# A change to a kernel

A Trainium2 kernel in raw Bass. Each change is traced through the code before it is run; then its result is given, and at the end why.

## The inputs

From the reference program:

~~~python
kernel_name = 'mk_gnn_preln_d1_gnn_r8_d8cb73'
_drawn_inputs = setup_inputs
def setup_inputs(seed: int=0):
    np.random.seed(seed)
    _w = jnp.asarray
    def _rec_inputs():
        import jax
        import jax.numpy as jnp
        _gk = jax.random.key(seed)
        x = -0.0001006 + 1 * jax.random.normal(jax.random.fold_in(_gk, 1), (12500, 48), jnp.float32)
        src = jax.random.randint(jax.random.fold_in(_gk, 2), (400000,), 0, 12500, jnp.int32)
        dst = jnp.minimum((12500 * jax.random.uniform(jax.random.fold_in(_gk, 3), (400000,)) ** 2.0).astype(jnp.int32), 99999)
        _o = jnp.argsort(dst, stable=True)
        src = src[_o]
        dst = dst[_o]
        edge_attr_32 = 0.000189758 + 1.00013 * jax.random.normal(jax.random.fold_in(_gk, 11), (400000, 32), jnp.float32)
        return (x, src, dst, edge_attr_32)
    x, src, dst, edge_attr_32 = _rec_inputs()
    def _L0_gnn_setup():
        import jax, jax.numpy as jnp
        import numpy as np
        N_NODES = 12500
        key = jax.random.key(seed)
        k1, k2, k3, k4, k5, k6 = jax.random.split(key, 6)
        node_dim, edge_dim, hidden = (48, 32, 128)
        E = 200000
        x = jax.random.normal(k1, (N_NODES, node_dim), dtype=jnp.float32)
        edge_index = jax.random.randint(k2, (2, E), 0, N_NODES, dtype=jnp.int64)
        edge_attr = jax.random.normal(k3, (E, edge_dim), dtype=jnp.float32)
        in_dim = 2 * node_dim + edge_dim
        s1 = 1.0 / np.sqrt(in_dim)
        s2 = 1.0 / np.sqrt(hidden)
        W1 = jax.random.uniform(k4, (in_dim, hidden), minval=-s1, maxval=s1, dtype=jnp.float32)
        b1 = jax.random.uniform(k5, (hidden,), minval=-s1, maxval=s1, dtype=jnp.float32)
        W2 = jax.random.uniform(k6, (hidden, node_dim), minval=-s2, maxval=s2, dtype=jnp.float32)
        b2 = jnp.zeros((node_dim,), dtype=jnp.float32)
        return {'x': x, 'edge_index': edge_index, 'edge_attr': edge_attr, 'W1': W1, 'b1': b1, 'W2': W2, 'b2': b2}
    _L0_gnn_all = _L0_gnn_setup()
    _L0_gnn_in = {k: v for k, v in _L0_gnn_all.items() if k in ('W1', 'b1', 'W2', 'b2')}
    del _L0_gnn_all
    return {'x': x, 'src': src, 'dst': dst, 'edge_attr_32': edge_attr_32, 'L0_gnn_W1': _L0_gnn_in['W1'], 'L0_gnn_b1': _L0_gnn_in['b1'], 'L0_gnn_W2': _L0_gnn_in['W2'], 'L0_gnn_b2': _L0_gnn_in['b2']}
def setup_inputs(seed=0):
    import zlib
    import numpy as np
    out = dict(_drawn_inputs(seed))
    spreads = {'L0_gnn_b2': (0.0, 0.1)}
    factors = {}
    for name, (base, spread) in spreads.items():
        noise = np.random.default_rng([zlib.crc32(name.encode()), seed]).standard_normal(out[name].shape)
        drawn = base * np.exp(spread * noise) if base else spread * noise
        out[name] = jnp.asarray(drawn.astype(out[name].dtype))
    for name, factor in factors.items():
        out[name] = (out[name] * factor).astype(out[name].dtype)
    return out
~~~

## The kernel

This version passes the check below. Parts that the changes do not touch are left out, as marked.

~~~python
from contextlib import ExitStack
import concourse.bass as bass
from concourse import mybir
F32 = mybir.dt.float32
I32 = mybir.dt.int32
F32R = mybir.dt.float32r
ALU = mybir.AluOpType
ACT = mybir.ActivationFunctionType
AX = mybir.AxisListType
ds = bass.ds
P = 128
BANK = 512
TILES = 4
SLOTS = 4
WIN = 48
EPS = 1e-5
PAD_NODE = 64
PERIOD = 8
BLOCKS = 10
PARTS = 10
RUN_COLS = 5
HT_SLOTS = 4
EARLY = 14
EARLY_A = 36
# ... lines 25 to 31 stand in the diff
    e_cols = TILES * P
    groups = n_tiles // TILES
    true_tiles = n_tiles - 3
    n_edges = true_tiles * P
    cycles = (groups + 1 - EARLY - LEAD) // (PERIOD + 1)
    items = cycles - 1
    fetched = LEAD + cycles * PERIOD
    early_tiles = EARLY * TILES
    p_cols = items * e_cols // P
    span = BLOCKS * P
    split = 2 * feat
    runs = TILES * PARTS // RUN_COLS
# ... lines 44 to 46 left out
    padded = node_tiles * P
    chunk_tiles, units = 14, 7
    chunks = node_tiles // chunk_tiles
    e_row = 64
    k_rows = e_row + edge_feat
# ... lines 52 to 60 stand in the diff
    assert chunks * chunk_tiles == node_tiles and chunk_tiles == 2 * units
# ... lines 62 to 70 stand in the diff
    ctx = ExitStack()
    with ctx:
        def sb(name, shape, dt=F32):
            return ctx.enter_context(nc.sbuf_tensor(name, shape, dt))
        def sem(name):
            return ctx.enter_context(nc.semaphore(name))
        nodes = sb("nodes", [P, padded])
        src_sb = sb("src_sb", [P, n_tiles], I32)
        dst_sb = sb("dst_sb", [P, n_tiles], I32)
        dst_rel = sb("dst_rel", [P, n_tiles])
        gath = sb("gath", [P, SLOTS, TILES, hidden])
        lhs = sb("lhs", [k_rows, SLOTS, e_cols])
# ... lines 83 to 90 stand in the diff
        work = sb("work", [P, node_tiles * feat])
        h_tab = sb("h_tab", [P, BLOCKS * PARTS, 2 * feat], F32R)
        h_tmp = sb("h_tmp", [P, 2, chunk_tiles, feat])
        p_hot_sb = sb("p_hot", [P, 2 * BLOCKS * P], F32R)
# ... lines 95 to 101 stand in the diff
        part_from = sb("part_from", [P, PARTS + 1])
# ... lines 103 to 109 left out
        b2_bc = sb("b2_bc", [P, feat])
        ident = sb("ident", [P, P])
        ones_row = sb("ones_row", [1, P])
        ones_col = sb("ones_col", [P, 1])
        iota_gen = sb("iota_gen", [P, gen_cols])
# ... lines 115 to 125 stand in the diff
        gen_msg = sb("gen_msg", [P, feat])
        out_sb = nodes[0:feat, 0:n_nodes]
        half_stage = chunk_tiles * 2 * hidden
        ab_stage = nodes[:, 0:2 * half_stage].rearrange("p (b j t h) -> p b j t h", b=2, j=chunk_tiles, t=2)
# ... lines 130 to 148 left out
        at = 0
# ... lines 150 to 162 left out
        inside = dst_sb[:].bitcast(F32)
        gen_z = gath[:, 0, 0, :]
        gen_b = gath[:, 1, 0, :]
        gen_a = gath[:, 2, 0, :]
        gen_zt = gath[:, 3, 0, :]
        ps = ctx.enter_context(nc.psum_tensor("ps", [P, 8, BANK], F32))
        ps_ab = ps[:, 0:4, :].rearrange("p s (j w) -> p s j w", j=2)
        ps_ht = ps[0:2 * feat, 4:6, 0:2 * P]
        ps_z = ps[:, 0:2, :]
        ps_sum = ps[:, 2, 0:2 * WIN]
# ... lines 173 to 179 stand in the diff
        key_iota_ps = ps[:, 7, WIN:WIN + BLOCKS]
        stores = ((0, 3), (3, 7))
        store_of = [k for k, (u0, u1) in enumerate(stores) for _ in range(u0, u1)]
        x_first, x_second, x_rest = sem("x_first"), sem("x_second"), sem("x_rest")
        x_tail, xt_in, pads_zero = sem("x_tail"), sem("xt_in"), sem("pads_zero")
        w_in, we_in, w2_in = sem("w_in"), sem("we_in"), sem("w2_in")
        dst_in, dst_nat_in, src_in = sem("dst_in"), sem("dst_nat_in"), sem("src_in")
        dst_float, dst_row_stored = sem("dst_float"), sem("dst_row_stored")
# ... lines 188 to 202 stand in the diff
        dst_loaded = [sem(f"dst_loaded{u}") for u in range(SLOTS)]
        z_ready, z_added, r_ready = sem("z_ready"), sem("z_added"), sem("r_ready")
# ... lines 205 to 210 stand in the diff
        key_step, key_stored = sem("key_step"), sem("key_stored")
# ... lines 212 to 215 left out
        p_picked, p_h_ready, p_turned, p_lhs_ready = sem("p_picked"), sem("p_h_ready"), sem("p_turned"), sem("p_lhs_ready")
        p_dst_hot, p_dst_hot_t, p_z_ready, p_r_ready = sem("p_dst_hot"), sem("p_dst_hot_t"), sem("p_z_ready"), sem("p_r_ready")
        p_b2_ready, p_summed, p_copied = sem("p_b2_ready"), sem("p_summed"), sem("p_copied")
        p_folded, p_out_added = sem("p_folded"), sem("p_out_added")
        early_in, early_step, early_var = sem("early_in"), sem("early_step"), sem("early_var")
        early_rows = [sem(f"early_rows{q}") for q in range(5)]
# ... lines 222 to 229 stand in the diff
            if k < LEAD:
# ... lines 231 to 243 left out
        def _(sp):
# ... lines 245 to 278 left out
            for c in range(chunks):
# ... lines 280 to 286 left out
                    sp.dma_start(dst_row, dst_nat).then_inc(dst_row_stored, 16)
# ... lines 288 to 297 stand in the diff
                    sp.wait_ge(dst_row_stored, 16)
                    sp.wait_ge(ones_ready, 4)
                    for k in range(SLOTS):
                        load_edges(k, 0, True)
                if c == 5:
                    sp.wait_ge(key_stored, 16)
                    sp.wait_ge(h_ready, chunks)
                    load_key(0, 0, True)
            def load_a(k, it):
                g, u = group_of(k, it), k % SLOTS
                base = sp.value_load(base_i[0:1, ds(g, 1)], min_val=0, max_val=n_nodes - WIN)
                sp.dma_start(rhs[0:WIN, u, :], a_table[ds(base, WIN), :]).then_inc(loaded[u], 16)
            def store_front(k):
                part = slice(k * front_piece, (k + 1) * front_piece)
                if k == 0:
                    sp.wait_ge(settled_ready, 1)
                    sp.wait_ge(out_added, fetched - late)
# ... lines 315 to 321 stand in the diff
                if not first:
                    sp.wait_ge(p_z_ready, place)
                sp.dma_start(p_dst_bc, dst_flat[:, ds(g * e_cols, e_cols)].partition_broadcast(WIN)).then_inc(p_dst_in, 16)
                sp.dma_start(p_lhs[feat:e_row, :], edge_t[0:edge_feat // 2, ds(g * e_cols, e_cols)]).then_inc(p_loaded, 16)
                sp.dma_start(p_lhs[e_row + WIN:P, :], edge_t[edge_feat // 2:edge_feat, ds(g * e_cols, e_cols)]
                             ).then_inc(p_loaded, 16)
                base = sp.value_load(base_i[0:1, ds(g, 1)], min_val=0, max_val=n_nodes - WIN)
                sp.dma_start(rhs_p[e_row:e_row + WIN, :], a_table[ds(base, WIN), :]).then_inc(p_loaded, 16)
            def cycle(c, it, first=False, final=False, more=True):
                for j in range(PERIOD):
                    k = LEAD + c * PERIOD + j
# ... lines 333 to 340 stand in the diff
                        load_tail(p_group(c - 1, it), place_p(c - 1, it))
# ... lines 342 to 349 stand in the diff
            cycle(1, 0)
# ... lines 351 to 354 left out
            with sp.Fori(0, cycles - 4 - EARLY) as it:
# ... lines 356 to 361 stand in the diff
                sp.wait_ge(out_added, fetched)
                sp.wait_ge(p_out_added, items + EARLY)
                def load_tile(t):
                    sp.dma_start(gen_idx[:, 0:1], src_t[:, ds(t, 1)], allow_slow_non_contiguous=True).then_inc(g_idx_in, 16)
                    sp.dma_start(gen_idx[:, 1:2], dst_t[:, ds(t, 1)], allow_slow_non_contiguous=True).then_inc(g_idx_in, 16)
                    sp.dma_start(lhs[e_row:k_rows, 1, 0:P], edge_t[:, ds(t * P, P)]).then_inc(g_e_in, 16)
                load_tile(0)
                with sp.Fori(1, true_tiles) as t:
                    sp.wait_ge(g_acc, t * rounds)
                    sp.sem_inc(waited)
                    load_tile(t)
                sp.wait_ge(g_acc, true_tiles * rounds)
# ... lines 374 to 388 stand in the diff
            nc.gpsimd.memset(ident[:], 0.0).then_inc(ident_zero, 1)
            pool.wait_ge(ident_zero, 1)
            nc.gpsimd.affine_select(out=ident[:], in_=ident[:], compare_op=ALU.not_equal, fill=1.0, base=0,
                                    pattern=[[-1, P]], channel_multiplier=1).then_inc(ident_ready, 1)
            nc.gpsimd.memset(ones_row[:], 1.0).then_inc(ones_ready, 1)
            nc.gpsimd.memset(ones_col[:], 1.0).then_inc(ones_ready, 1)
            nc.gpsimd.memset(lhs[0:e_row, :, :], 0.0).then_inc(ones_ready, 1)
            nc.gpsimd.memset(rhs[0:e_row, :, :], 0.0).then_inc(ones_ready, 1)
            nc.gpsimd.iota(iota_gen[:], [[1, gen_cols]], base=0, channel_multiplier=0,
                           allow_small_or_imprecise_dtypes=True).then_inc(iota_ready, 1)
            nc.gpsimd.iota(gen_off[:], [[gen_cols, gen_k]], base=0, channel_multiplier=0,
                           allow_small_or_imprecise_dtypes=True).then_inc(iota_ready, 1)
            nc.gpsimd.iota(iota_part[:], [[0, 1]], base=0, channel_multiplier=1,
# ... lines 402 to 408 stand in the diff
                for t in range(count):
# ... lines 410 to 424 stand in the diff
                    pool.wait_ge(early_ready, 1)
                gather_group(k, 0)
            with pool.Fori(0, cycles) as it:
                for k in range(LEAD, LEAD + PERIOD):
                    gather_group(k, it)
            pool.wait_ge(flag_ready, 1)
            outside = pool.value_load(flag[0:1, 0:1], min_val=0, max_val=n_edges)
# ... lines 432 to 443 stand in the diff
        def _(act):
# ... lines 445 to 451 left out
            def take_ht(n):
# ... lines 453 to 455 left out
                nc.scalar.copy(h_t[0:2 * feat, n % HT_SLOTS, :], ps_ht[:, n % 2, :]).then_inc(ht_ready, 1)
# ... lines 457 to 464 stand in the diff
            root(0)
            act.wait_ge(w_in, 80)
            nc.scalar.copy(w_ab[:, 0, :, :], w_raw[:]).then_inc(w_hi_ready, 1)
            keep_hi(0)
            take_ht(0)
            for c in range(chunks):
                for u in range(units):
                    if u == 1 and c + 1 < chunks:
                        root(c + 1)
                    if u == 3 and c + 1 < chunks:
                        keep_hi(c + 1)
# ... lines 476 to 499 stand in the diff
                nc.scalar.copy(idx[:, u, :], src_sb[:, ds(g * TILES, TILES)]).then_inc(idx_ready, 1)
            def weigh_b2(k, it):
                s, u = it * PERIOD + k, k % SLOTS
                act.wait_ge(hott_ready, s + 1)
# ... lines 504 to 512 stand in the diff
                z = gath[:, u, :, :]
                nc.scalar.activation(z, z, ACT.Relu).then_inc(r_ready, 1)
            def pick(r, c, it):
                n, t, q = c + it, r // 2, r % 2
                act.wait_ge(p_run_done, n * runs + r + 1)
# ... lines 518 to 521 left out
                for j in range(RUN_COLS):
                    m = nc.scalar.activation(
                        p_sel[:, t % 2, RUN_COLS * q + j, :], ps_run[:, r % 2, j * split:(j + 1) * split], ACT.Copy,
                        scale=p_mask[:, RUN_COLS * q + j, t:t + 1])
# ... lines 526 to 530 left out
            def keep_early_hi(c, it):
                if c:
                    act.wait_ge(p_turned, place_e(c - 1, it) + 1)
                    act.wait_ge(early_lo, c + it)
                else:
                    act.wait_ge(early_ready, 2)
                nc.scalar.copy(early_pair[:, :, 0, :], early_h[:, ds(it * TILES + c * TILES, TILES), :]).then_inc(early_hi, 1)
            def rectify_tail(place, first=False):
# ... lines 539 to 545 stand in the diff
            def cycle(c, it, first=False, final=False):
# ... lines 547 to 597 left out
        def _(dve):
# ... lines 599 to 631 left out
            def early_stats(q):
# ... lines 633 to 642 left out
                nc.vector.tensor_tensor(sq, xc, xc, ALU.mult).then_inc(early_step, 1)
                dve.wait_ge(early_step, 4 * q + 3)
                nc.vector.tensor_reduce(early_stat[:, 1, part], sq, AX.X, ALU.add).then_inc(early_step, 1)
                dve.wait_ge(early_step, 4 * q + 4)
                nc.vector.tensor_scalar(early_stat[:, 2, part], early_stat[:, 1, part], 1.0 / feat, EPS, ALU.mult, ALU.add
                                        ).then_inc(early_var, 1)
            nc.vector.memset(w_raw[:], 0.0).then_inc(pads_zero, 1)
# ... lines 650 to 661 stand in the diff
            dve.wait_ge(w_hi_ready, 1)
            nc.vector.tensor_tensor(w_ab[:, 1, :, :], w_raw[:], w_ab[:, 0, :, :].bitcast(F32), ALU.subtract
# ... lines 664 to 687 left out
            def find_rel():
# ... lines 689 to 693 left out
                nc.vector.tensor_tensor(
                    dst_rel[:].rearrange("p (g t) -> p g t", t=TILES), dst_sb[:].rearrange("p (g t) -> p g t", t=TILES),
                    base_bc.unsqueeze(2).to_broadcast([P, groups, TILES]), ALU.subtract).then_inc(rel_ready, 1)
            asides = {2: find_bases, 3: float_dst, 4: split_keys, 5: lambda: early_stats(0)}
            for c in range(2, chunks):
                stats(c, c - 1, asides.get(c))
# ... lines 700 to 714 stand in the diff
            dve.wait_ge(settled_step, 1)
            nc.vector.tensor_scalar(late_min[:, 1:2], late_min[:, 0:1], float(front), None, ALU.is_ge
                                    ).then_inc(settled_step, 1)
# ... lines 718 to 736 stand in the diff
            def make_hot(k, it):
                s, g, u = it * PERIOD + k, group_of(k, it), k % SLOTS
                if k >= SLOTS:
                    dve.wait_ge(summed, s - SLOTS + 1)
                nc.vector.tensor_tensor(
                    onehot[:, u, :, :], iota_ps.unsqueeze(1).to_broadcast([P, TILES, WIN]),
                    dst_rel[:, ds(g * TILES, TILES)].unsqueeze(2).to_broadcast([P, TILES, WIN]),
                    ALU.is_equal).then_inc(hot_ready, 1)
# ... lines 745 to 840 left out
            def cycle(c, it, first=False, final=False, more=True):
                for j in range(PERIOD):
# ... lines 843 to 863 left out
                    if j == 6 and not final:
                        sum_picked(1, c, it)
                    if j == 7 and more:
# ... lines 867 to 872 stand in the diff
# ... lines 873 to 913 left out
            for k in range(fetched, fetched + 3):
# ... lines 915 to 920 left out
                if k == fetched:
                    copy_sums_tail(place_p(items - 1, 0))
            add_out(fetched - 1, 0, place_p(items - 1, 0))
            outside = dve.value_load(flag[0:1, 0:1], min_val=0, max_val=n_edges)
# ... lines 925 to 930 stand in the diff
                                                   ALU.is_lt, ALU.mult).then_inc(g_step, 1)
                    dve.wait_ge(g_step, 6 * t + 2)
                    nc.vector.tensor_scalar(gen_dst[:, 0:1], gen_dst[:, 1:2], -1.0, 1.0, ALU.mult, ALU.add
                                            ).then_inc(g_step, 1)
                    dve.wait_ge(g_step, 6 * t + 3)
                    nc.vector.scalar_tensor_tensor(gen_dst[:, 1:2], gen_idx[:, 1:2], 1.0, gen_dst[:, 0:1],
                                                   ALU.add, ALU.mult).then_inc(g_step, 1)
# ... lines 938 to 964 left out
        def _(pe):
# ... lines 966 to 974 left out
            def products(n):
# ... lines 976 to 978 left out
                for j in range(2):
                    for w in range(2):
                        mm = nc.tensor.matmul(ps_ab[:, n % 4, j, :],
                                              h_t[:, n % HT_SLOTS, j * P:(j + 1) * P],
                                              w_ab[:, w, :, :].rearrange("p t h -> p (t h)"), start=(w == 0), stop=(w == 1))
                mm.then_inc(prod_ready, 1)
# ... lines 985 to 988 left out
            for n in range(chunks * units):
                products(n)
# ... lines 991 to 998 stand in the diff
            def make_z(k, it):
                s, u = it * PERIOD + k, k % SLOTS
                pe.wait_ge(hott_ready, s + 1)
                for t in range(TILES):
                    mm = nc.tensor.matmul(ps_z[:, k % 2, t * P:(t + 1) * P], lhs[:, u, t * P:(t + 1) * P],
                                          rhs[:, u, :], start=True, stop=True)
                mm.then_inc(z_ready, 1)
            def make_sums(k, it):
                s, u = it * PERIOD + k, k % SLOTS
                pe.wait_ge(r_ready, s + 1)
                for t in range(TILES):
                    mm = nc.tensor.matmul(ps_sum[:, k % 2 * WIN:(k % 2 + 1) * WIN], gath[:, u, t, :], onehot[:, u, t, :],
                                          start=(t == 0), stop=(t == TILES - 1))
                mm.then_inc(summed, 1)
# ... lines 1013 to 1020 stand in the diff
                    pe.wait_ge(p_picked, n * runs + r - 1)
                for i in range(BLOCKS):
                    first = i + RUN_COLS * BLOCKS * q
                    mm = nc.tensor.matmul(
# ... lines 1025 to 1027 left out
                mm.then_inc(p_run_done, 1)
# ... lines 1029 to 1042 left out
            def make_z_tail(place):
                pe.wait_ge(p_lhs_ready, place + 1)
                for t in range(TILES):
                    mm = nc.tensor.matmul(ps_p[:, t * P:(t + 1) * P], p_lhs[:, t * P:(t + 1) * P], rhs_p[:],
                                          start=True, stop=True)
                mm.then_inc(p_z_ready, 1)
            def make_sums_tail(place):
                pe.wait_ge(p_r_ready, place + 1)
                pe.wait_ge(p_dst_hot, place + 1)
                for t in range(TILES):
                    mm = nc.tensor.matmul(ps_sum_p, p_r[:, t, :], p_onehot[:, t, :], start=(t == 0), stop=(t == TILES - 1))
                mm.then_inc(p_summed, 1)
            def fold_tail(place):
# ... lines 1056 to 1063 stand in the diff
                    k = LEAD + c * PERIOD + j
# ... lines 1065 to 1074 left out
                    if j == 7 and not first:
# ... lines 1076 to 1081 stand in the diff
                        fold(k - 3, it)
                    if j == 0 and c > 1:
# ... lines 1084 to 1092 stand in the diff
            make_z(2, 0)
# ... lines 1094 to 1103 left out
            for k in range(fetched, fetched + 3):
# ... lines 1105 to 1107 left out
                if k % 2 == 0:
# ... lines 1109 to 1114 stand in the diff
                pe.wait_ge(p_out_added, items + EARLY)
                with pe.Fori(0, true_tiles) as t:
# ... lines 1117 to 1126 left out
                    with pe.Fori(0, rounds) as r:
                        pe.wait_ge(g_hot, t * rounds + r + 1)
                        for k in range(gen_k):
                            mm = nc.tensor.matmul(ps[0:feat, 3 + k, 0:gen_cols], gen_msg[:], gen_oh[:, k, :].bitcast(F32),
                                                  start=True, stop=True)
# ... lines 1132 to 1137 stand in the diff
    x = np.asarray(x)
    n, main = x.shape[0], x.shape[0] // P * P
    short = -len(src) % (TILES * P)
    src = np.concatenate([np.asarray(src), np.zeros(short, np.int32)])
    dst = np.concatenate([np.asarray(dst), np.full(short, n + PAD_NODE, np.int32)])
    edge = np.concatenate([np.asarray(edge), np.zeros((short, edge.shape[1]), np.float32)])
# ... lines 1144 to 1150 stand in the diff
    import numpy as np
# ... lines 1152 to 1156 left out
    for name, a in zip(_INS, given):
        arrays[f"in_{name}"] = a
        args.append(nc.dram_tensor(f"in_{name}", a.shape, mybir.dt.from_np(a.dtype), kind="ExternalInput").ap())
# ... lines 1160 to 1163 stand in the diff
~~~

## The check

Each version is built for the chip and then run in the instruction-level simulator with its race detector on. The run must end, and the outputs must be finite and agree with the reference within bounds. A version can fail by a data race, a semaphore race, a deadlock, NaN or inf, wrong values, a read of memory that it has not written, or a refusal by the build. The simulator fills memory that was never written with NaN and refuses most reads of bytes that still belong to an earlier tile.

## Change 1, to the kernel above

~~~diff
--- before.py
+++ after.py
@@ -25,7 +25,8 @@
 EARLY_B = 20
 LEAD = 4
 def gnn(nc, x_rows, x_main, x_last, x_t, src_t, src_p, dst_t, dst_n, edge_t, w1, b1, w2, b2, out_t):
-    feat, n_nodes = x_t.shape
+    blocks, feat, block_cols = x_t.shape
+    n_nodes = blocks * block_cols
     edge_feat, edge_cols = edge_t.shape
     hidden = w1.shape[1]
     n_tiles = edge_cols // P
@@ -52,9 +53,9 @@
     h_rows = 2 * feat + 1
     late = 16
     late_groups = late + 2
-    front = n_nodes * 95 // 100
-    pieces = 5
-    piece, front_piece = n_nodes // pieces, front // pieces
+    front_blocks, front_pieces, pieces = blocks - 1, 4, 5
+    front = front_blocks * block_cols
+    piece, front_piece = blocks // pieces, front_blocks // front_pieces
     gen_cols, gen_k = 500, 5
     rounds = n_nodes // (gen_cols * gen_k)
     assert hidden == P and 0 < last < P and feat == WIN and k_rows <= P
@@ -62,9 +63,8 @@
     assert groups * e_cols == edge_cols and EARLY + LEAD + cycles * (PERIOD + 1) == groups + 1 and cycles > EARLY + 5
     assert BLOCKS * PARTS >= node_tiles and RUN_COLS * split <= BANK and runs == PERIOD
     assert PERIOD == 2 * SLOTS and LEAD == SLOTS and early_tiles == EARLY_A + EARLY_B
-    assert rounds * gen_cols * gen_k == n_nodes and piece * pieces == n_nodes and front_piece * pieces == front
-    a_table = nc.dram_tensor("a_table", [padded, hidden], F32).ap()
-    b_table = nc.dram_tensor("b_table", [padded, hidden], F32).ap()
+    assert rounds * gen_cols * gen_k == n_nodes and piece * pieces == blocks and front_piece * front_pieces == front_blocks
+    ab_table = nc.dram_tensor("ab_table", [2 * padded, hidden], F32).ap()
     dst_row = nc.dram_tensor("dst_row", [P, n_tiles], F32).ap()
     key_row = nc.dram_tensor("key_row", [P, p_cols], F32).ap()
     base_row = nc.dram_tensor("base_row", [1, groups], F32).ap()
@@ -83,8 +83,8 @@
         rhs = sb("rhs", [k_rows, SLOTS, hidden])
         onehot = sb("onehot", [P, SLOTS, TILES, WIN])
         deg = sb("deg", [WIN, SLOTS])
-        b2_deg = sb("b2_deg", [e_row + WIN, 2, feat])
-        pair_ident = sb("pair_ident", [e_row + WIN, 2 * WIN])
+        deg_diag = sb("deg_diag", [WIN, 2, 2 * WIN], F32R)
+        b2_two = sb("b2_two", [P, 2, feat], F32R)
         sums = sb("sums", [P, 2 * WIN])
         sums_p = sb("sums_p", [P, WIN])
         idx = sb("idx", [P, SLOTS, TILES], I32)
@@ -95,7 +95,7 @@
         early_pair = sb("early_pair", [P, TILES, 2, feat], F32R)
         p_h = sb("p_h", [P, TILES, 2, feat], F32R)
         rhs_p = sb("rhs_p", [P, hidden])
-        p_b2_deg = sb("p_b2_deg", [P, feat])
+        p_deg_diag = sb("p_deg_diag", [P, WIN], F32R)
         p_deg = sb("p_deg", [P, 1])
         key_sb = sb("key_sb", [P, 3, p_cols])
         key_iota = sb("key_iota", [P, BLOCKS])
@@ -115,11 +115,13 @@
         iota_part = sb("iota_part", [P, 1])
         base_f = sb("base_f", [1, groups])
         base_i = sb("base_i", [1, groups], I32)
-        covered = sb("covered", [P, 1])
+        covered = sb("covered", [P, 4])
+        cov_total = sb("cov_total", [1, 1])
         flag = sb("flag", [1, 1], I32)
         late_min = sb("late_min", [1, 2])
         settled = sb("settled", [1, 1], I32)
         gen_idx = sb("gen_idx", [P, 2], I32)
+        gen_row = sb("gen_row", [P, 2], I32)
         gen_dst = sb("gen_dst", [P, 2])
         gen_rel = sb("gen_rel", [P, gen_k])
         gen_off = sb("gen_off", [P, gen_k])
@@ -173,7 +175,7 @@
         ps_out = ps[0:feat, 3, 0:2 * WIN]
         ps_sum_p = ps[:, 2, 2 * WIN:3 * WIN]
         ps_out_p = ps[0:feat, 3, 2 * WIN:3 * WIN]
-        ps_cov = ps[0:1, 4, 0:1]
+        ps_cov = ps[0:1, 4, 0:4]
         ps_run = ps[:, 4:6, 0:RUN_COLS * split]
         ps_p = ps[:, 6, :]
         iota_ps = ps[:, 7, 0:WIN]
@@ -188,15 +190,15 @@
         tail_zero, ident_zero, ident_ready = sem("tail_zero"), sem("ident_zero"), sem("ident_ready")
         ones_ready, iota_ready, iota_copied = sem("ones_ready"), sem("iota_ready"), sem("iota_copied")
         base_ready, base_stored, base_spread = sem("base_ready"), sem("base_stored"), sem("base_spread")
-        rel_ready, pair_zero, pair_ready = sem("rel_ready"), sem("pair_zero"), sem("pair_ready")
+        rel_ready, src_doubled = sem("rel_ready"), sem("src_doubled")
+        b2_hi_ready, b2_lo_ready, cov_added = sem("b2_hi_ready"), sem("b2_lo_ready"), sem("cov_added")
         first_ready, inside_step = sem("first_ready"), sem("inside_step")
         cov_summed, flag_ready = sem("cov_summed"), sem("flag_ready")
         settled_step, settled_ready = sem("settled_step"), sem("settled_ready")
         stat_step, var_ready, std_ready, rstd_ready = sem("stat_step"), sem("var_ready"), sem("std_ready"), sem("rstd_ready")
         h_ready, h_turned, ht_ready = sem("h_ready"), sem("h_turned"), sem("ht_ready")
         prod_ready, ab_ready = sem("prod_ready"), sem("ab_ready")
-        b_stored = [[sem(f"b_stored{k}_{b}") for b in range(2)] for k in range(len(stores))]
-        a_stored = [[sem(f"a_stored{k}_{b}") for b in range(2)] for k in range(len(stores))]
+        ab_stored = [[sem(f"ab_stored{k}_{b}") for b in range(2)] for k in range(len(stores))]
         idx_ready, hot_ready, hott_ready = sem("idx_ready"), sem("hot_ready"), sem("hott_ready")
         gathered = [sem(f"gathered{u}") for u in range(SLOTS)]
         loaded = [sem(f"loaded{u}") for u in range(SLOTS)]
@@ -205,6 +207,7 @@
         summed, sums_copied, b2_ready = sem("summed"), sem("sums_copied"), sem("b2_ready")
         folded, out_added = sem("folded"), sem("out_added")
         out_stored = sem("out_stored")
+        g_rows = sem("g_rows")
         g_idx_in, g_e_in, g_gathered = sem("g_idx_in"), sem("g_e_in"), sem("g_gathered")
         g_z, g_step, g_r, g_turned, g_rt = sem("g_z"), sem("g_step"), sem("g_r"), sem("g_turned"), sem("g_rt")
         g_prod, g_msg, g_hot, g_sum, g_acc = sem("g_prod"), sem("g_msg"), sem("g_hot"), sem("g_sum"), sem("g_acc")
@@ -222,8 +225,11 @@
         early_std, early_rstd, early_ready = sem("early_std"), sem("early_rstd"), sem("early_ready")
         early_hi, early_lo = sem("early_hi"), sem("early_lo")
         waited = sem("waited")
-        a_rows = a_table.rearrange("(j p) h -> p j h", p=P)
-        b_rows = b_table.rearrange("(j p) h -> p j h", p=P)
+        ab_rows = ab_table.rearrange("(j p t) h -> p j (t h)", p=P, t=2)
+        a_table = ab_table.rearrange("(n t) h -> n (t h)", t=2)[:, 0:hidden]
+        out_blocks = out_sb.rearrange("f (b c) -> f b c", c=block_cols)
+        x_blocks = x_t.rearrange("b f c -> f b c")
+        out_t_blocks = out_t.rearrange("b f c -> f b c")
         dst_flat = dst_row.rearrange("p t -> (p t)").unsqueeze(0)
         key_flat = key_row.rearrange("p t -> (p t)").unsqueeze(0)
         def group_of(k, it):
@@ -288,10 +294,9 @@
                 for k, (u0, u1) in enumerate(stores):
                     sp.wait_ge(ab_ready, c * units + u1)
                     j0, j1 = c * chunk_tiles + 2 * u0, c * chunk_tiles + 2 * u1
-                    sp.dma_start(b_rows[:, j0:j1, :], ab_stage[:, c % 2, 2 * u0:2 * u1, 1, :]
-                                 ).then_inc(b_stored[k][c % 2], 16)
-                    sp.dma_start(a_rows[:, j0:j1, :], ab_stage[:, c % 2, 2 * u0:2 * u1, 0, :]
-                                 ).then_inc(a_stored[k][c % 2], 16)
+                    sp.dma_start(ab_rows[:, j0:j1, :],
+                                 ab_stage[:, c % 2, 2 * u0:2 * u1, :, :].rearrange("p j t h -> p j (t h)")
+                                 ).then_inc(ab_stored[k][c % 2], 16)
                 if c == 4:
                     sp.wait_ge(key_step, PARTS)
                     sp.dma_start(key_row, key_sb[:, 2, :]).then_inc(key_stored, 16)
@@ -315,7 +320,7 @@
                     sp.wait_ge(p_out_added, place_p(items - 1, 0))
                 front_settled = sp.value_load(settled[0:1, 0:1], min_val=0, max_val=1)
                 with sp.If(front_settled > 0):
-                    sp.dma_start(out_t[:, part], out_sb[:, part]).then_inc(out_stored, 16)
+                    sp.dma_start(out_t_blocks[:, part, :], out_blocks[:, part, :]).then_inc(out_stored, 16)
                 with sp.Else():
                     sp.nop()
             def load_tail(g, place, first=False):
@@ -333,8 +338,6 @@
                     if k >= SLOTS:
                         load_edges(k, it, False)
                         load_a(k, it)
-                    if final and j >= 3:
-                        store_front(j - 3)
                     if j == 0 and 0 < c <= EARLY:
                         load_tail(c - 1 + it, place_e(c - 1, it), c == 1)
                     if j == (4 if c <= EARLY else 0) and not first:
@@ -342,8 +345,8 @@
                     if j == PERIOD - 1 and more:
                         load_key(c + 1, it)
             for k in range(len(stores)):
-                sp.wait_ge(a_stored[k][0], 16 * ((chunks + 1) // 2))
-                sp.wait_ge(a_stored[k][1], 16 * (chunks // 2))
+                sp.wait_ge(ab_stored[k][0], 16 * ((chunks + 1) // 2))
+                sp.wait_ge(ab_stored[k][1], 16 * (chunks // 2))
             for k in range(SLOTS):
                 load_a(k, 0)
             cycle(0, 0, first=True)
@@ -356,6 +359,8 @@
                 cycle(EARLY + 2, it)
             cycle(cycles - 2, 0, more=False)
             cycle(cycles - 1, 0, final=True, more=False)
+            for k in range(front_pieces):
+                store_front(k)
             sp.wait_ge(flag_ready, 1)
             outside = sp.value_load(flag[0:1, 0:1], min_val=0, max_val=n_edges)
             with sp.If(outside > 0):
@@ -374,15 +379,15 @@
             with sp.Else():
                 sp.wait_ge(out_added, fetched)
                 sp.wait_ge(p_out_added, items + EARLY)
-            sp.dma_start(out_t[:, front:n_nodes], out_sb[:, front:n_nodes]).then_inc(out_stored, 16)
+            sp.dma_start(out_t_blocks[:, front_blocks:blocks, :], out_blocks[:, front_blocks:blocks, :]).then_inc(out_stored, 16)
             front_settled = sp.value_load(settled[0:1, 0:1], min_val=0, max_val=1)
             with sp.If(front_settled < 1):
-                for k in range(pieces):
+                for k in range(front_pieces):
                     part = slice(k * front_piece, (k + 1) * front_piece)
-                    sp.dma_start(out_t[:, part], out_sb[:, part]).then_inc(out_stored, 16)
+                    sp.dma_start(out_t_blocks[:, part, :], out_blocks[:, part, :]).then_inc(out_stored, 16)
             with sp.Else():
                 sp.nop()
-            sp.wait_ge(out_stored, 16 * (pieces + 1))
+            sp.wait_ge(out_stored, 16 * (front_pieces + 1))
         @block.gpsimd
         def _(pool):
             nc.gpsimd.memset(x_sb[:, full, :], 0.0).then_inc(tail_zero, 1)
@@ -402,7 +407,7 @@
                            allow_small_or_imprecise_dtypes=True).then_inc(iota_ready, 1)
             nc.gpsimd.iota(key_iota[:], [[P, BLOCKS]], base=0, channel_multiplier=1,
                            allow_small_or_imprecise_dtypes=True).then_inc(iota_ready, 1)
-            nc.gpsimd.iota(part_from[:], [[span, PARTS + 1]], base=0, channel_multiplier=0,
+            nc.gpsimd.iota(part_from[:], [[2 * span, PARTS + 1]], base=0, channel_multiplier=0,
                            allow_small_or_imprecise_dtypes=True).then_inc(iota_ready, 1)
             pool.wait_ge(early_in, 16)
             for q, (rows, first, count) in enumerate(early_parts):
@@ -410,15 +415,15 @@
                     pool.indirect_dma_start(rows[:, t, :], None, x_rows, bass.IndirectOffsetOnAxis(
                         ap=src_sb[:, first + t:first + t + 1], axis=0)).then_inc(early_rows[q], 16)
             for k in range(len(stores)):
-                pool.wait_ge(b_stored[k][0], 16 * ((chunks + 1) // 2))
-                pool.wait_ge(b_stored[k][1], 16 * (chunks // 2))
+                pool.wait_ge(ab_stored[k][0], 16 * ((chunks + 1) // 2))
+                pool.wait_ge(ab_stored[k][1], 16 * (chunks // 2))
             def gather_group(k, it):
                 s, u = it * PERIOD + k, k % SLOTS
                 pool.wait_ge(idx_ready, s + 1)
                 pool.sem_inc(waited)
                 for t in range(TILES):
                     pool.indirect_dma_start(
-                        gath[:, u, t, :], None, b_table,
+                        gath[:, u, t, :], None, ab_table,
                         bass.IndirectOffsetOnAxis(ap=idx[:, u, t:t + 1], axis=0)).then_inc(gathered[u], 16)
             for k in range(LEAD):
                 if k == 2:
@@ -432,12 +437,12 @@
             with pool.If(outside > 0):
                 pool.wait_ge(summed, fetched)
                 with pool.Fori(0, true_tiles) as t:
-                    pool.wait_ge(g_idx_in, 32 * (t + 1))
+                    pool.wait_ge(g_rows, 2 * (t + 1))
                     pool.sem_inc(waited)
-                    pool.indirect_dma_start(gen_b, None, b_table, bass.IndirectOffsetOnAxis(
-                        ap=gen_idx[:, 0:1], axis=0)).then_inc(g_gathered, 16)
-                    pool.indirect_dma_start(gen_a, None, a_table, bass.IndirectOffsetOnAxis(
-                        ap=gen_idx[:, 1:2], axis=0)).then_inc(g_gathered, 16)
+                    pool.indirect_dma_start(gen_b, None, ab_table, bass.IndirectOffsetOnAxis(
+                        ap=gen_row[:, 0:1], axis=0)).then_inc(g_gathered, 16)
+                    pool.indirect_dma_start(gen_a, None, ab_table, bass.IndirectOffsetOnAxis(
+                        ap=gen_row[:, 1:2], axis=0)).then_inc(g_gathered, 16)
             with pool.Else():
                 pool.nop()
         @block.scalar
@@ -457,8 +462,7 @@
             def take_ab(c, u):
                 act.wait_ge(prod_ready, c * units + u + 1)
                 if c >= 2:
-                    act.wait_ge(b_stored[store_of[u]][c % 2], 16 * (c // 2))
-                    act.wait_ge(a_stored[store_of[u]][c % 2], 16 * (c // 2))
+                    act.wait_ge(ab_stored[store_of[u]][c % 2], 16 * (c // 2))
                 nc.scalar.copy(ab_stage[:, c % 2, 2 * u:2 * u + 2, :, :].rearrange("p j t h -> p j (t h)"),
                                ps_ab[:, (c * units + u) % 4, :, :]).then_inc(ab_ready, 1)
             act.dma_start(src_sb[:, 0:early_tiles], src_t[:, 0:early_tiles]).then_inc(early_in, 16)
@@ -476,24 +480,22 @@
                     if c * units + u + 1 < chunks * units:
                         take_ht(c * units + u + 1)
                     take_ab(c, u)
-                    if c == chunks - 1 and u == 0:
-                        act.wait_ge(src_in, 32)
-                        for s in range(SLOTS):
-                            nc.scalar.copy(idx[:, s, :], src_sb[:, (EARLY + s) * TILES:(EARLY + s + 1) * TILES]
-                                           ).then_inc(idx_ready, 1)
             act.wait_ge(iota_ready, 5)
             nc.scalar.copy(iota_ps, iota_gen[:, 0:WIN]).then_inc(iota_copied, 1)
             nc.scalar.copy(key_iota_ps, key_iota[:]).then_inc(iota_copied, 1)
+            act.wait_ge(src_doubled, 1)
+            for s in range(SLOTS):
+                nc.scalar.copy(idx[:, s, :], src_sb[:, (EARLY + s) * TILES:(EARLY + s + 1) * TILES]).then_inc(idx_ready, 1)
             act.wait_ge(w2_in, 32)
+            nc.scalar.copy(b2_two[:, 0, :], b2_bc[:]).then_inc(b2_hi_ready, 1)
             for k in range(len(stores)):
-                act.wait_ge(b_stored[k][0], 16 * ((chunks + 1) // 2))
-                act.wait_ge(b_stored[k][1], 16 * (chunks // 2))
-                act.wait_ge(a_stored[k][0], 16 * ((chunks + 1) // 2))
-                act.wait_ge(a_stored[k][1], 16 * (chunks // 2))
+                act.wait_ge(ab_stored[k][0], 16 * ((chunks + 1) // 2))
+                act.wait_ge(ab_stored[k][1], 16 * (chunks // 2))
             act.wait_ge(rel_ready, 1)
             act.wait_ge(first_ready, 1)
             def load_x(k):
-                act.dma_start(out_sb[:, k * piece:(k + 1) * piece], x_t[:, k * piece:(k + 1) * piece]).then_inc(xt_in, 16)
+                part = slice(k * piece, (k + 1) * piece)
+                act.dma_start(out_blocks[:, part, :], x_blocks[:, part, :]).then_inc(xt_in, 16)
             def take_idx(k, it):
                 s, g, u = it * PERIOD + k, group_of(k, it), k % SLOTS
                 act.wait_ge(summed, s - SLOTS + 1)
@@ -504,9 +506,8 @@
                 if k >= 4:
                     act.wait_ge(folded, it * (PERIOD // 2) + k // 2 - 1)
                 act.sem_inc(waited)
-                r = e_row * (k % 2)
-                nc.scalar.activation(b2_deg[r:r + WIN, k // 2 % 2, :], b2_bc[0:WIN, :], ACT.Copy, scale=deg[:, u:u + 1]
-                                     ).then_inc(b2_ready, 1)
+                nc.scalar.activation(deg_diag[:, k // 2 % 2, k % 2 * WIN:(k % 2 + 1) * WIN], ident[0:WIN, 0:WIN], ACT.Copy,
+                                     scale=deg[:, u:u + 1]).then_inc(b2_ready, 1)
             def rectify(k, it):
                 s, u = it * PERIOD + k, k % SLOTS
                 act.wait_ge(z_added, s + 1)
@@ -539,7 +540,7 @@
                 if not first:
                     act.wait_ge(p_folded, place)
                 act.sem_inc(waited)
-                nc.scalar.activation(p_b2_deg[e_row:e_row + WIN, :], b2_bc[e_row:e_row + WIN, :], ACT.Copy,
+                nc.scalar.activation(p_deg_diag[e_row:e_row + WIN, :], ident[e_row:e_row + WIN, e_row:e_row + WIN], ACT.Copy,
                                      scale=p_deg[e_row:e_row + WIN, :]).then_inc(p_b2_ready, 1)
                 act.wait_ge(p_z_ready, place + 1)
                 nc.scalar.activation(p_r, ps_p.rearrange("p (t h) -> p t h", t=TILES), ACT.Relu).then_inc(p_r_ready, 1)
@@ -650,12 +651,6 @@
             dve.wait_ge(ident_ready, 1)
             nc.vector.tensor_copy(ident_r[:], ident[:]).then_inc(pads_zero, 1)
             nc.vector.memset(h_t[2 * feat:h_rows, :, :].bitcast(F32), 1.0).then_inc(pads_zero, 1)
-            nc.vector.memset(b2_deg[:], 0.0).then_inc(pair_zero, 1)
-            nc.vector.memset(pair_ident[:], 0.0).then_inc(pair_zero, 1)
-            dve.wait_ge(pair_zero, 2)
-            nc.vector.tensor_copy(pair_ident[0:WIN, 0:WIN], ident[0:WIN, 0:WIN]).then_inc(pair_ready, 1)
-            nc.vector.tensor_copy(pair_ident[e_row:e_row + WIN, WIN:2 * WIN],
-                                  ident[e_row:e_row + WIN, e_row:e_row + WIN]).then_inc(pair_ready, 1)
             dve.wait_ge(x_first, 16)
             stats(0)
             write_h(0)
@@ -700,15 +695,16 @@
                 write_h(c)
             split_lo(chunks - 1)
             nc.vector.memset(h_tab[:, node_tiles:BLOCKS * PARTS, :].bitcast(F32), 0.0).then_inc(wide_zero, 1)
+            dve.wait_ge(src_in, 32)
+            nc.vector.tensor_scalar(src_sb[:, early_tiles:n_tiles], src_sb[:, early_tiles:n_tiles], 2.0, 1.0,
+                                    ALU.mult, ALU.add).then_inc(src_doubled, 1)
             find_rel()
+            dve.wait_ge(b2_hi_ready, 1)
+            nc.vector.tensor_tensor(b2_two[:, 1, :], b2_bc[:], b2_two[:, 0, :].bitcast(F32), ALU.subtract
+                                    ).then_inc(b2_lo_ready, 1)
             early_stats(1)
             early_stats(2)
             early_stats(3)
-            dve.wait_ge(rel_ready, 1)
-            nc.vector.tensor_scalar(inside, dst_rel[:], 0.0, None, ALU.is_ge).then_inc(inside_step, 1)
-            dve.wait_ge(inside_step, 1)
-            nc.vector.scalar_tensor_tensor(inside, dst_rel[:], float(WIN), inside, ALU.is_lt, ALU.mult,
-                                           accum_out=covered[:]).then_inc(inside_step, 1)
             early_stats(4)
             nc.vector.tensor_reduce(late_min[:, 0:1], base_f[:, groups - late_groups:groups], AX.X, ALU.min
                                     ).then_inc(settled_step, 1)
@@ -718,19 +714,30 @@
             dve.wait_ge(early_std, 1)
             nc.vector.reciprocal(early_stat[:, 4, :], early_stat[:, 3, :]).then_inc(early_rstd, 1)
             dve.wait_ge(early_rstd, 1)
-            dve.wait_ge(inside_step, 2)
+            dve.wait_ge(rel_ready, 1)
             for rows, first, count in ((early_b, EARLY_A, EARLY_B), (early_a, 0, EARLY_A)):
                 part = slice(first, first + count)
                 nc.vector.scalar_tensor_tensor(early_h[:, part, :], rows, 0.0,
                                                early_stat[:, 4, part].unsqueeze(2).to_broadcast([P, count, feat]),
                                                ALU.max, ALU.mult).then_inc(early_ready, 1)
-            dve.wait_ge(cov_summed, 1)
-            nc.vector.tensor_scalar(flag[:], ps_cov, -1.0, float(n_edges), ALU.mult, ALU.add
-                                    ).then_inc(flag_ready, 1)
-            dve.wait_ge(settled_step, 2)
-            dve.wait_ge(flag_ready, 1)
-            nc.vector.scalar_tensor_tensor(settled[:], flag[:], 0.0, late_min[:, 1:2], ALU.is_equal, ALU.mult
-                                           ).then_inc(settled_ready, 1)
+            def count_inside(q):
+                part = slice(q * (n_tiles // 4), (q + 1) * (n_tiles // 4))
+                if q == 0:
+                    dve.wait_ge(early_lo, EARLY)
+                nc.vector.tensor_scalar(inside[:, part], dst_rel[:, part], 0.0, None, ALU.is_ge).then_inc(inside_step, 1)
+                dve.wait_ge(inside_step, 2 * q + 1)
+                nc.vector.scalar_tensor_tensor(inside[:, part], dst_rel[:, part], float(WIN), inside[:, part],
+                                               ALU.is_lt, ALU.mult, accum_out=covered[:, q:q + 1]).then_inc(inside_step, 1)
+            def judge():
+                dve.wait_ge(cov_summed, 1)
+                nc.vector.tensor_reduce(cov_total[:], ps_cov, AX.X, ALU.add).then_inc(cov_added, 1)
+                dve.wait_ge(cov_added, 1)
+                nc.vector.tensor_scalar(flag[:], cov_total[:], -1.0, float(n_edges), ALU.mult, ALU.add
+                                        ).then_inc(flag_ready, 1)
+                dve.wait_ge(settled_step, 2)
+                dve.wait_ge(flag_ready, 1)
+                nc.vector.scalar_tensor_tensor(settled[:], flag[:], 0.0, late_min[:, 1:2], ALU.is_equal, ALU.mult
+                                               ).then_inc(settled_ready, 1)
             dve.wait_ge(iota_copied, 2)
             dve.wait_ge(first_ready, 1)
             dve.wait_ge(ones_ready, 4)
@@ -867,6 +874,10 @@
                         key_hot(0, c + 1, it)
                     if j == 6 and c < EARLY:
                         split_early(c, it)
+                    if c == cycles - 2 and j % 2 == 0:
+                        count_inside(j // 2)
+                    if final and j == 3:
+                        judge()
                     make_hot(k, it)
                     make_hot_t(k, it)
                     ends_e = 0 < c <= EARLY
@@ -925,6 +936,8 @@
             with dve.If(outside > 0):
                 with dve.Fori(0, true_tiles) as t:
                     dve.wait_ge(g_idx_in, 32 * (t + 1))
+                    nc.vector.tensor_scalar(gen_row[:, 0:1], gen_idx[:, 0:1], 2.0, 1.0, ALU.mult, ALU.add).then_inc(g_rows, 1)
+                    nc.vector.tensor_scalar(gen_row[:, 1:2], gen_idx[:, 1:2], 2.0, None, ALU.mult).then_inc(g_rows, 1)
                     nc.vector.tensor_scalar(gen_dst[:, 0:1], dst_rel[:, ds(t, 1)], 0.0, None, ALU.is_ge).then_inc(g_step, 1)
                     dve.wait_ge(g_step, 6 * t + 1)
                     nc.vector.scalar_tensor_tensor(gen_dst[:, 1:2], dst_rel[:, ds(t, 1)], float(WIN), gen_dst[:, 0:1],
@@ -991,8 +1004,6 @@
                 if n + 2 < chunks * units:
                     turn_h(n + 2)
             pe.wait_ge(ones_ready, 4)
-            pe.wait_ge(inside_step, 2)
-            nc.tensor.matmul(ps_cov, covered[:], ones_col[:], start=True, stop=True).then_inc(cov_summed, 1)
             pe.wait_ge(we_in, 16 * SLOTS + 48)
             pe.wait_ge(w2_in, 32)
             pe.wait_ge(ab_ready, chunks * units)
@@ -1013,8 +1024,9 @@
             def fold(k, it):
                 pe.wait_ge(sums_copied, it * (PERIOD // 2) + k // 2 + 1)
                 nc.tensor.matmul(ps_out, w2_sb[:], sums[:], start=True, stop=False)
-                nc.tensor.matmul(ps_out, b2_deg[:, k // 2 % 2, :], pair_ident[:], start=False, stop=True
-                                 ).then_inc(folded, 1)
+                for h in range(2):
+                    mm = nc.tensor.matmul(ps_out, b2_two[0:WIN, h, :], deg_diag[:, k // 2 % 2, :], start=False, stop=(h == 1))
+                mm.then_inc(folded, 1)
             def run_p(r, c, it):
                 n, t, q = c + it, r // 2, r % 2
                 if r >= 2 or c:
@@ -1056,8 +1068,10 @@
                 pe.wait_ge(p_copied, place + 1)
                 pe.wait_ge(p_b2_ready, place + 1)
                 nc.tensor.matmul(ps_out_p, w2_sb[:], sums_p[:], start=True, stop=False)
-                nc.tensor.matmul(ps_out_p, p_b2_deg[e_row:e_row + WIN, :], ident[e_row:e_row + WIN, e_row:e_row + WIN],
-                                 start=False, stop=True).then_inc(p_folded, 1)
+                for h in range(2):
+                    mm = nc.tensor.matmul(ps_out_p, b2_two[e_row:e_row + WIN, h, :], p_deg_diag[e_row:e_row + WIN, :],
+                                          start=False, stop=(h == 1))
+                mm.then_inc(p_folded, 1)
             def cycle(c, it, first=False, final=False):
                 ends_e = 0 < c <= EARLY
                 for j in range(PERIOD):
@@ -1076,6 +1090,10 @@
                         make_sums_tail(place_p(c - 1, it))
                     if j == 7 and c < EARLY:
                         turn_e(c, it)
+                    if final and j == 2:
+                        pe.wait_ge(inside_step, 8)
+                        pe.wait_ge(p_picked, items * runs)
+                        nc.tensor.matmul(ps_cov, ones_col[:], covered[:], start=True, stop=True).then_inc(cov_summed, 1)
                     if not final:
                         run_p(j, c, it)
                     if j % 2 == 0:
@@ -1084,9 +1102,8 @@
                         fold_tail(place_p(c - 2, it))
                     if j == 4 and ends_e:
                         fold_tail(place_e(c - 1, it))
-            pe.wait_ge(pair_ready, 2)
+            pe.wait_ge(b2_lo_ready, 1)
             pe.wait_ge(wide_zero, 1)
-            pe.wait_ge(flag_ready, 1)
             make_z(0, 0)
             make_z(1, 0)
             make_sums(0, 0)
@@ -1109,6 +1126,7 @@
                     fold(k - 3, 0)
                 if k == fetched:
                     fold_tail(place_p(items - 1, 0))
+            pe.wait_ge(flag_ready, 1)
             outside = pe.value_load(flag[0:1, 0:1], min_val=0, max_val=n_edges)
             with pe.If(outside > 0):
                 pe.wait_ge(out_added, fetched)
@@ -1132,6 +1150,7 @@
                         mm.then_inc(g_sum, 1)
             with pe.Else():
                 pe.nop()
+X_COLS = 500
 _INS = ["x_rows", "x_main", "x_last", "x_t", "src_t", "src_p", "dst_t", "dst_n", "edge_t", "w1", "b1", "w2", "b2"]
 def layouts(x, src, dst, edge, w1, b1, w2, b2):
     import numpy as np
@@ -1144,7 +1163,7 @@
     own = src.reshape(-1, TILES * P)[EARLY + LEAD + PERIOD::PERIOD + 1]
     return [np.ascontiguousarray(a) for a in (
         x,
-        x[:main].reshape(-1, P, x.shape[1]).transpose(1, 0, 2), x[main:], x.T,
+        x[:main].reshape(-1, P, x.shape[1]).transpose(1, 0, 2), x[main:], x.T.reshape(x.shape[1], -1, X_COLS).transpose(1, 0, 2),
         src.reshape(-1, P).T, own.reshape(P, -1), dst.reshape(-1, P).T, dst.reshape(P, -1), edge.T,
         np.asarray(w1), np.asarray(b1).reshape(1, -1), np.asarray(w2), np.asarray(b2))]
 def kernel(x, src, dst, edge_attr_32, L0_gnn_W1, L0_gnn_b1, L0_gnn_W2, L0_gnn_b2):
@@ -1160,4 +1179,5 @@
     out = nc.dram_tensor("out_t", given[3].shape, F32, kind="ExternalOutput").ap()
     gnn(nc, *args, out)
     r = run_bass_kernel_spmd(nc, [arrays], core_ids=[0])
-    return np.ascontiguousarray(r.results[0]["out_t"].T)
+    out = r.results[0]["out_t"]
+    return np.ascontiguousarray(out.transpose(0, 2, 1).reshape(-1, out.shape[1]))
~~~

### Trace

**Step 1. Hunks in order.**
- Shapes: `x_t` becomes [25, 48, 500]; `front_blocks` 24, `front` 12000 (was 11875), `piece` 5, `front_piece` 6.
- One `ab_table` of 25088 rows replaces `a_table` and `b_table`.
- SBUF: `deg_diag`, `b2_two`, `p_deg_diag`, `cov_total`, `gen_row` in; `b2_deg`, `pair_ident`, `p_b2_deg` out; `covered` has 4 columns.
- PSUM: `ps_cov` is bank 4, 4 columns. Semaphores: `ab_stored`, `src_doubled`, `b2_hi_ready`, `b2_lo_ready`, `cov_added`, `g_rows` in; `pair_*`, `a_stored`, `b_stored` out.
- SP: one AB store per part, blocked output stores, `store_front` after the last cycle.
- Pool: `part_from` step 2*span; gathers from `ab_table`.
- Act: idx copies after `src_doubled`; `b2_two` hi; degree diagonals.
- DVE: doubles `src_sb`, b2 lo, `count_inside`, `judge`, `gen_row`.
- PE: two bias matmuls per fold, coverage matmul in the last cycle, `flag_ready` wait at the end.
- Host: blocked layouts.

**Step 2. Sizes.** 400000 edges give 384 padding, n_tiles 3128, groups 782, true_tiles 3125. cycles = (783-18)/9 = 85, items 84, fetched 684, runs 8. The asserts hold: 5*5 = 25, 6*4 = 24, 5*500*5 = 12500.

**Step 3. The table.** `"(j p t) h -> p j (t h)"` puts node n = j*128+p, half t, at row 2n+t. The stage has t=0 for A and t=1 for B, as the old stores show. `a_table` is the first 128 of each 256-wide row, so A of n. B needs row 2*src+1. Both merges are contiguous.

Each (store, parity) semaphore gets 4 increments for c=0,2,4,6 and 3 for c=1,3,5. SP, Pool and Act wait 16*4 and 16*3. `take_ab` at c=2 waits 16, after c=0's store. A single transfer now covers both halves, so the stage reuse is closed by `act.wait_ge(ab_stored[store_of[u]][c % 2], 16 * (c // 2))`.

**Step 4. Doubled sources: do early gathers see them?** They index rows of `x_rows` with columns 0:56; the doubling starts at `early_tiles` = 56. The maximum is 24999, exact in fp32 and below 25088. DVE waits `src_in` 32 first. Act's idx copies wait `src_doubled`, and later `take_idx` follows on Act.

DVE itself may read `src_sb` later for `p_mask`. A same-engine read needs a semaphore. DVE waits `b2_hi_ready`, which Act raises only after its wait on `src_doubled`, so that chain orders it.

**Step 5. Is part_from consistent?** 2s+1 >= 2*1280*q exactly when s >= 1280*q, and the same for the upper bound. A mask made from `src_sb` is right. The keys come from `src_p`, undoubled; if `split_keys` used `part_from`, they would break. Those lines are left out; an array of PARTS+1 bounds suits the mask. This stays open.

**Step 6. Start-up deadlock?** Act waits `src_doubled`; DVE reaches it after the last `split_lo`, which needs Act's `keep_hi(6)`, already issued. DVE waits `b2_hi_ready`; Act needs `iota_ready`, `src_doubled` and `w2_in`. No cycle appears.

**Step 7. Bias matmuls.** Stationary `b2_two[0:48, h, :]` is [48,48], moving `deg_diag` slot is [48,96], output [48,96]: sum over k of b2[f]*diag[k,n] = b2[f]*deg[n]. Degrees up to 512 need few mantissa bits; hi plus lo restores b2. All F32R operands are written as F32R, by Act copy, Act activation and DVE subtract.

Tail operands all sit on partitions 64:112, and the ident block there is diagonal. Only start=True on the first matmul of each group, and groups on bank 3 follow each other on PE, so `has_written` bits hold (the Trainium skill's PSUM page: a later matmul without the first flag adds where bits are set).

Reuse: pair n waits `folded` >= n-1, which frees pair n-2's slot. Both 48-column halves are written per pair. The `b2_ready` consumer is left out, but the increment is in the same place. `ident` reaches Act through DVE's `ident_ready` wait and `src_doubled`. `b2_bc[:]` now reads all 128 partitions; its load is left out, its declaration is [P, feat]. PE waits `b2_lo_ready`.

**Step 8. count_inside overwrites `dst_sb`.** The old wait of `inside_step` 2 before writing `early_h` suggests that `early_h` (2688 columns) lies there. Could Act still read it? The write comes at c=83, q=0, after `dve.wait_ge(early_lo, EARLY)`. Act's `keep_early_hi` for the last group feeds `early_hi`, ahead of the lo subtraction that raises `early_lo` to 14. The lines of `split_early` are left out, but lo needs hi. `find_rel` is done by `rel_ready`.

The Fori cycles have c=2 and c=16, so the four counts run once, in `cycle(cycles - 2, 0)`: parts of 782, 4*782 = 3128. Waits 1, 3, 5, 7 and a total of 8. Padding has dst 12564 and base at most 12452, so it is not counted; the total is 400000.

**Step 9. Coverage matmul.** [P,1] by [P,4] gives [1,4]. Bank 4 also holds `ps_run[0]`. PE waits `p_picked` 84*8 = 672, all picks, and the final cycle issues no run. DVE's `judge` read comes after `cov_summed`. No collision is visible.

Deadlock? PE at final j=2 needs DVE's c=83 counts and Act's last pick; DVE blocks at final j=3 before `make_hot`. PE up to j=2 needs one-hots up to that group, already issued. Some PE and Act lines between are left out; the lag shown (`fold(k - 3)`, runs waiting n*runs+r-1) fits. Moving PE's `flag_ready` wait to the end avoids a circular need.

**Step 10. Front stores.** Group 764 starts at edge 391168: u = 0.978, dst about 11954, below 12000. So `settled` is probably 0. Is that wrong? `store_front` takes the nop, and the later If stores four pieces; with the last block it is 5*16, matching `16 * (front_pieces + 1)`. With settled 1 the four come early, same count. It costs time only.

**Step 11. Blocked x and output.** `x.T.reshape(48,-1,500).transpose(1,0,2)` and `out.transpose(0,2,1).reshape(-1,48)` invert properly. SBUF partitions stay in dim 0. `load_x` follows both `ab_stored` waits.

**Step 12. General path.** `gen_row` gets 2s+1 and 2d; Pool waits 2(t+1). Reuse is gated by `g_acc` through the next load.

**Step 13. Space.** Removed 960 bytes, added about 1368; growth near 0.4 KiB. The total cannot be formed from the printed lines, though the buffers are large. Semaphores fall in number.

**Step 14. Weighing.** No fault is found in the printed lines. Open points are `part_from` in unseen key code, tight SBUF, and the wait order at final j=2 and 3. The riskiest new access is the write of `inside` over `dst_sb`, closed by `dve.wait_ge(early_lo, EARLY)`. The forecast is a pass.

Verdict before the run: it passes the check (chance of passing: 82 in 100).

### Result

The version failed with a data race.

~~~text
PsumBankConflict: PSUM bank conflict (core 0): PE WRITE(ps) and the earlier PE WRITE(ps) both use PSUM bank 3, partitions 0-31, and nothing orders them: the earlier instruction is PE instruction #589 and engine PE is only synchronized with PE instructions through #572. PSUM collision: two Tensor Engine matmuls from different row tiles (stationary operands at SBUF partitions 0 and 64, tiling mode 64x128) write the same PSUM bank quadrant (partitions 0-47 and 0-47) without ordering. The PE array runs different row tiles of one tiling mode concurrently; on trn2 this is NRT error 1004 (PSUM_COLLISION) at 4 or more fp32 columns per matmul and silently wrong sums at 1-2 columns.
Prior Instruction I-8084 :  PE Matmult out=[dt.float32@ps_set+1536:[[4096, 48], [1, 96]]] in=[dt.float32r@deg_diag_set:[[192, 48], [1, 96]], dt.float32r@b2_two_set+48:[[96, 48], [1, 48]]] start_tensor_calc=False stop_tensor_calc=True tile_size=(64, 64) tile_position=(0, 0)  update:S[folded]++1
Current Instruction I-8088 :  PE Matmult out=[dt.float32@ps_set+1632:[[4096, 48], [1, 48]]] in=[dt.float32r@p_deg_diag_set+3072:[[48, 48], [1, 48]], dt.float32r@b2_two_set+6144:[[96, 48], [1, 48]]] start_tensor_calc=False stop_tensor_calc=False tile_size=(64, 64) tile_position=(64, 0) 
~~~

## Trying a fix

The earlier write, I-8084 (#589), is `fold`'s `h` = 1 matmul: `b2_two[0:WIN, ...]`, 48 rows from partition 0, tile position (0, 0). The current one, I-8088, is `fold_tail`'s `h` = 0 matmul: its operands start at partition 64, position (64, 0). Both have tile size (64, 64) and write bank 3, partitions 0 to 47. Distinct columns do not help, nor does PE queue order between row tiles. Before the change `fold` contracted all 112 rows of `b2_deg`, a taller tile; the change to `b2_two[0:WIN, h, :]` set it off. A repair must put both bias products on one row tile. Moving the tail's diagonal to partition 0 needs no new buffer or wait, and the old `weigh_b2` also shifted partitions on Act. No second such pair is printed.

~~~diff
--- before.py
+++ after.py
@@ -541,5 +541,5 @@
                     act.wait_ge(p_folded, place)
                 act.sem_inc(waited)
-                nc.scalar.activation(p_deg_diag[e_row:e_row + WIN, :], ident[e_row:e_row + WIN, e_row:e_row + WIN], ACT.Copy,
+                nc.scalar.activation(p_deg_diag[0:WIN, :], ident[e_row:e_row + WIN, e_row:e_row + WIN], ACT.Copy,
                                      scale=p_deg[e_row:e_row + WIN, :]).then_inc(p_b2_ready, 1)
                 act.wait_ge(p_z_ready, place + 1)
@@ -1070,5 +1070,5 @@
                 nc.tensor.matmul(ps_out_p, w2_sb[:], sums_p[:], start=True, stop=False)
                 for h in range(2):
-                    mm = nc.tensor.matmul(ps_out_p, b2_two[e_row:e_row + WIN, h, :], p_deg_diag[e_row:e_row + WIN, :],
+                    mm = nc.tensor.matmul(ps_out_p, b2_two[0:WIN, h, :], p_deg_diag[0:WIN, :],
                                           start=False, stop=(h == 1))
                 mm.then_inc(p_folded, 1)
~~~

Both bias products now use 48 rows from partition 0, so their row tile is the same and queue order suffices. The Act input and scale stay together on partitions 64 to 111; only the output moves, and 48 partitions fit. `p_folded` and `p_b2_ready` still guard the buffer, and no space or count changes. The remaining risk is a fault hidden behind the first: the unseen users of `part_from`, or the late coverage count and bank 4. Chance of passing: 82 in 100.

The patched version passed the check.

The run confirms that a common row tile for both bias products clears the report; the patched version was not run on a chip. The patch cures the fault and gives up no part of the change; no printed matmul now reads rows 48 and up of `b2_two`, though DVE's subtract still reads its first half there. "A repair must put both bias products on one row tile" is false: completion waits between the two row tiles, from `fold` to `fold_tail` and from `fold_tail` to the next `fold` where no other wait orders them, or a taller contraction over zeroed rows, would serve too.

## Why change 1 failed

Two matmuls of one tiling mode whose stationary operands lie in different row tiles may not write the same PSUM bank quadrant unordered. The Trainium skill's PSUM page says this for chips too, and the tiling guide it quotes leaves the synchronization to software. The full-row `w2_sb` matmul between the two gets no credit from the checker. In the passing kernel `b2_deg[:, k // 2 % 2, :]` had 112 partitions, so `fold` held no 64-row tile.

That page reports error 1004 for overlapping row tiles. Whether the full-row matmul between keeps these two apart on a chip was not run and is not stated here.

The trace in hindsight. Step 7 went wrong. It noted "Stationary `b2_two[0:48, h, :]`" and "Tail operands all sit on partitions 64:112", then closed with "groups on bank 3 follow each other on PE, so `has_written` bits hold". That took PE issue order as enough for two writes into one bank. It is not enough across row tiles of one tiling mode that write the same bank quadrant.

The step had both start partitions and the shared bank in hand. `ps_out_p = ps[0:feat, 3, 2 * WIN:3 * WIN]`, the call of `fold_tail` after `fold` in `cycle`, and the removed operand `b2_deg`, declared `[e_row + WIN, 2, feat]`, would have shown the second row tile. The accumulate flags were checked; the array rows were not.

Step 14 then named the `inside` overwrite as riskiest, which the runs did not implicate, and the patched version passes with it unchanged. The byte counts of step 13 and the store counts of step 10 recount correctly.

To carry over. When a change shortens a matmul's contraction to 64 partitions or fewer, or moves the start partition or the output bank of such a short matmul, list every other matmul into the same PSUM bank and quadrant with its stationary start partition. Different row tiles of one tiling mode need an explicit order; PE queue order does not supply it.
